# A change to a kernel

A Trainium2 kernel in raw Bass. Each change is traced through the code before it is run; then its result is given, and at the end why.

## The inputs

From the reference program:

~~~python
kernel_name = 'mk_decoder_preln_d4_seqx_r8_3357f6'
~~~

The reference program's inputs, by name, type and shape:

~~~text
x: float32 [8, 128, 128]
ctx_1024: float32 [8, 128, 128]
mask_BxSxS2_bf0: bool [8, 128, 128]
L0_attn_Wq: float32 [128, 1024]
L0_attn_Wkv: float32 [128, 64]
L0_attn_null_kv: float32 [64]
L0_attn_Wout: float32 [1024, 128]
L0_xattn_Wk: float32 [128, 128]
L0_xattn_bk: float32 [128]
L0_xattn_Wq: float32 [128, 128]
L0_xattn_bq: float32 [128]
L0_xattn_Wv: float32 [128, 128]
L0_xattn_bv: float32 [128]
L0_xattn_W1: float32 [128, 512]
L0_xattn_b1: float32 [512]
L0_xattn_W2: float32 [512, 128]
L0_xattn_b2: float32 [128]
L0_ffn_w_gate: float32 [512, 128]
L0_ffn_w_up: float32 [512, 128]
L0_ffn_w_down: float32 [128, 512]
L1_attn_in_proj_w: float32 [644, 128]
L1_attn_conv_w: float32 [384, 4]
L1_attn_conv_b: float32 [384]
L1_attn_init_states: float32 [4, 64, 64]
L1_attn_dt_bias: float32 [4]
L1_attn_A_log: float32 [4]
L1_attn_D: float32 [4]
L1_attn_norm_w: float32 [256]
L1_attn_out_proj_w: float32 [128, 256]
L1_xattn_wq_w: float32 [128, 128]
L1_xattn_wq_b: float32 [128]
L1_xattn_wk_w: float32 [128, 128]
L1_xattn_wk_b: float32 [128]
L1_xattn_wv_w: float32 [128, 128]
L1_xattn_wv_b: float32 [128]
L1_xattn_wo_w: float32 [128, 128]
L1_xattn_wo_b: float32 [128]
L1_ffn_router_scale: float32 [128]
L1_ffn_router_w: float32 [128, 8]
L1_ffn_gating_w: float32 [8, 2, 256, 128]
L1_ffn_linear_w: float32 [8, 256, 128]
L1_ffn_per_expert_scale: float32 [8]
L2_attn_Wq: float32 [128, 768]
L2_attn_Wk: float32 [128, 768]
L2_attn_Wv: float32 [128, 1536]
L2_attn_Wg: float32 [128, 1536]
L2_attn_Wo: float32 [1536, 128]
L2_attn_conv_q: float32 [768, 4]
L2_attn_conv_k: float32 [768, 4]
L2_attn_conv_v: float32 [1536, 4]
L2_attn_Wgk: float32 [128, 12]
L2_attn_Wb: float32 [128, 12]
L2_attn_b_b: float32 [12]
L2_attn_A_log: float32 [12]
L2_attn_dt_bias: float32 [12]
L2_attn_g_norm_weight: float32 [128]
L2_xattn_w_q: float32 [128, 128]
L2_xattn_b_q: float32 [128]
L2_xattn_w_k: float32 [128, 128]
L2_xattn_b_k: float32 [128]
L2_xattn_w_v: float32 [128, 128]
L2_xattn_b_v: float32 [128]
L2_xattn_w_o: float32 [128, 128]
L2_xattn_b_o: float32 [128]
L2_ffn_router_w: float32 [64, 128]
L2_ffn_correction_bias: float32 [64]
L2_ffn_up_w: float32 [64, 128, 64]
L2_ffn_down_w: float32 [64, 64, 128]
L2_ffn_shared_up_w: float32 [128, 256]
L2_ffn_shared_down_w: float32 [256, 128]
L3_attn_w_r: float32 [128, 128]
L3_attn_w_k: float32 [128, 128]
L3_attn_w_v: float32 [128, 128]
L3_attn_w_g: float32 [128, 128]
L3_attn_w_o: float32 [128, 128]
L3_attn_time_maa_k: float32 [128]
L3_attn_time_maa_v: float32 [128]
L3_attn_time_maa_r: float32 [128]
L3_attn_time_maa_g: float32 [128]
L3_attn_time_decay: float32 [16]
L3_attn_time_faaaa: float32 [16]
L3_attn_ln_g: float32 [128]
L3_attn_ln_b: float32 [128]
L3_xattn_Wq: float32 [128, 128]
L3_xattn_Wk: float32 [128, 128]
L3_xattn_Wv: float32 [128, 128]
L3_xattn_Wo: float32 [128, 128]
L3_ffn_W1: float32 [8, 128, 512]
L3_ffn_b1: float32 [8, 512]
L3_ffn_W2: float32 [8, 512, 128]
L3_ffn_b2: float32 [8, 128]
L3_ffn_Wr: float32 [128, 8]
L3_ffn_br: float32 [8]
~~~

## The kernel

This version passes the check below. Parts that the changes do not touch are left out, as marked.

~~~python
import numpy as np
import concourse.bass as bass
from concourse import mybir
F32 = mybir.dt.float32
BF16 = mybir.dt.bfloat16
U8 = mybir.dt.uint8
ALU = mybir.AluOpType
ACT = mybir.ActivationFunctionType
X = mybir.AxisListType.X
B, T, D = 8, 128, 128
H, HD = 16, 8
TOK = B * T
HALF = 512
# ... lines 14 to 21 left out
def pipeline(engine, step, per, lag, units=None):
# ... lines 23 to 31 left out
def has_unit(i, r, back, per, units=None):
    units = B // 2 * per if units is None else units
    return not isinstance(i, int) or 0 <= per * i + r - back < units
class Stage:
# ... lines 36 to 43 left out
    def sb(self, name, shape, dtype=F32):
        return self.nc.alloc_sbuf_tensor(f"{self.name}_{name}", shape, dtype)
    def sem(self, name):
        return self.nc.alloc_semaphore(f"{self.name}_{name}")
class Pack:
    def __init__(self, tile, places, loaded):
        self.tile, self.places, self.loaded = tile, places, loaded
    def __getitem__(self, name):
        at, rows, cols = self.places[name]
# ... lines 53 to 55 left out
def bc(ap, axis, n):
    a = ap.unsqueeze(axis)
    shape = list(a.shape)
    shape[axis] = n
    return a.to_broadcast(shape)
def rows_of(ap, n):
    return ap.rearrange("p (a b) -> p a b", a=n)
def layer_norm(nc, g, st, loads, awaited):
    norm = Norm(nc, g, st, name="first_")
# ... lines 65 to 91 left out
def turn_context(nc, g, loads):
    with Stage(nc, "context") as st:
        ctx = st.sb("ctx", [T, B, D])
        loaded, turned = st.sem("loaded"), st.sem("turned")
# ... lines 96 to 132 left out
class Norm:
    def __init__(self, nc, g, st, ahead=False, name="norm_"):
        self.nc, self.g = nc, g
        name = "ahead_" if ahead else name
        (self.var_ready, self.rstd_ready, self.h_ready, self.turned, self.hT_kept) = (
            st.sem(name + s) for s in ("var_ready", "rstd_ready", "h_ready", "turned", "hT_kept"))
        self.stats, self.moments, self.var, self.rstd, self.power = g.norm_scratch
        self.rooted, self.scaled, self.kept = 0, 0, 0
# ... lines 141 to 144 left out
    def take_moments(self, dve, half, eps=1e-5):
# ... lines 146 to 156 left out
    def invert(self, pool, half):
        if half < self.rooted:
            return
        b = slice(4 * half, 4 * half + 4)
        pool.wait_ge(self.var_ready, half + 1 - self.rooted)
        self.nc.gpsimd.tensor_tensor(self.rstd[:, b], self.var[:, b], self.power[:, b], ALU.pow).then_inc(self.rstd_ready, 1)
# ... lines 163 to 171 left out
    def turn(self, pe, half, bank):
        if half < self.kept:
            return
        for j in range(4):
            if half >= self.scaled:
                pe.wait_ge(self.h_ready, 4 * (half - self.scaled) + j + 1)
            last = self.nc.tensor.transpose(bank[:, j * T:(j + 1) * T], self.g.h[:, 4 * half + j, :], self.g.ident)
        last.then_inc(self.turned, 1)
# ... lines 180 to 182 left out
    def keep(self, act, half, bank):
        if half < self.kept:
            return
        self.await_turned(act, half)
        self.nc.scalar.activation(self.g.hT[:, half * HALF:(half + 1) * HALF], bank[:], ACT.Copy).then_inc(self.hT_kept, 1)
# ... lines 188 to 190 left out
def multi_query_attention(nc, g, w, st):
    NH, DH, Q = 16, 64, 4
    UNITS = B * NH // Q
    SCALE = DH ** -0.5
    W = T + 2
    norm, ahead = Norm(nc, g, st), Norm(nc, g, st, ahead=True)
    qT, kvT, kv = st.sb("qT", [128, NH // 2, TOK]), st.sb("kvT", [128, B, W]), st.sb("kv", [T, B, DH])
    causal, null_wide = st.sb("causal", [T, W], BF16), st.sb("null_wide", [128, T])
    top, shift, sums, inv = (st.sb(s, [T, 4, Q]) for s in ("top", "shift", "sums", "inv"))
    p, pT, oT = st.sb("p", [T, 4, Q, W]), st.sb("pT", [T, 3, Q * T]), st.sb("oT", [128, 4, 2 * T])
    (made, kept_act, kept_dve, null_ready, null_done, scored, shifted, exped, inverted, normed, turned, pT_kept_act,
     pT_kept_dve, mixed, oT_kept, projected, added) = (
        st.sem(s) for s in ("made", "kept_act", "kept_dve", "null_ready", "null_done", "scored", "shifted", "exped",
                            "inverted", "normed", "turned", "pT_kept_act", "pT_kept_dve", "mixed", "oT_kept",
                            "projected", "added"))
    bank = g.bank
    tps, oT_bank, out_bank = bank[6], bank[7][:, 0:2 * T], bank[7][:, 2 * T:3 * T]
# ... lines 208 to 213 left out
    def part(i):
# ... lines 215 to 222 left out
    def queries(i):
        j, half = (Q0.index(i), 0) if i in Q0 else (Q1.index(i), 1)
        return qT[:, j, half * HALF:(half + 1) * HALF]
    def keys(half):
# ... lines 227 to 230 left out
    with nc.Block() as block:
# ... lines 232 to 252 left out
        def _(pe):
# ... lines 254 to 267 left out
            def scores(s):
# ... lines 269 to 281 left out
                for a in range(2):
                    nc.tensor.matmul(bank[k + a][:, 0:2 * W], g.ident_bf[:], bc(causal[:], 1, 2), start=True, stop=False,
                                     skip_group_check=True)
                for j in range(2):
                    for a in range(2):
                        last = nc.tensor.matmul(bank[k + a][:, j * W:(j + 1) * W],
                                                qT[64 * a:64 * a + 64, 2 * q + j, n * T:(n + 1) * T],
                                                kvT[64 * a:64 * a + 64, n, :], start=False, stop=True,
                                                skip_group_check=True)
                last.then_inc(scored, 1)
            def turn(m):
                pe.wait_ge(normed, m + 1)
                if m >= 1:
                    await_pT(pe, m - 1)
                for i in range(Q):
                    last = nc.tensor.transpose(tps[:, i * T:(i + 1) * T], p[:, m % 4, i, 0:T], g.ident)
                last.then_inc(turned, 1)
            def mix(m):
# ... lines 300 to 308 left out
            def project(h):
                pe.wait_ge(oT_kept, min(2 * h + 3, UNITS))
                if h >= 1:
                    pe.wait_ge(added, h)
                for m in (2 * h, 2 * h + 1):
                    for j in range(2):
                        pair = 2 * (m % 4) + j
                        last = nc.tensor.matmul(out_bank, oT[:, m % 4, j * T:(j + 1) * T],
                                                w["wout"][:, pair * D:(pair + 1) * D],
                                                start=(m % 2 == 0 and j == 0), stop=(m % 2 == 1 and j == 1))
                last.then_inc(projected, 1)
# ... lines 320 to 357 left out
        def _(act):
# ... lines 359 to 364 left out
            def weigh(s):
                act.wait_ge(shifted, s + 1)
                if s >= 4:
                    act.wait_ge(turned, s - 3)
                k = 2 * (s % 3)
                for a in range(2):
                    for j in range(2):
                        i = 2 * a + j
                        last = nc.scalar.activation(p[:, s % 4, i, 0:T + 1], bank[k + a][:, j * W:j * W + T + 1], ACT.Exp,
                                                    bias=shift[:, s % 4, i:i + 1], scale=SCALE,
                                                    accum_out=sums[:, s % 4, i:i + 1])
                last.then_inc(exped, 1)
# ... lines 377 to 401 left out
        def _(dve):
# ... lines 403 to 408 left out
            def keep_values(i, half):
                dve.wait_ge(made, MADE.index(i) + 1)
                nc.vector.tensor_tensor(kv[:, 4 * half:4 * half + 4, :], rows_of(part(i)[:, 0:4 * DH], 4),
                                        bc(w["null_row"][:, 0:DH], 1, 4), ALU.subtract).then_inc(kept_dve, 1)
            def find_shift(s):
# ... lines 414 to 416 left out
                nc.vector.tensor_scalar(shift[:, s % 4, :], top[:, s % 4, :], -SCALE, None, ALU.mult).then_inc(shifted, 1)
            def invert(m):
                dve.wait_ge(exped, m + 1)
                nc.vector.reciprocal(inv[:, m % 4, :], sums[:, m % 4, :]).then_inc(inverted, 1)
            def keep_turned(m):
                dve.wait_ge(turned, m + 1)
                if m >= 3:
                    dve.wait_ge(mixed, m - 2)
                nc.vector.tensor_copy(pT[:, m % 3, :], tps[:]).then_inc(pT_kept_dve, 1)
            def keep_mixed(m):
                dve.wait_ge(mixed, m + 1)
                if m >= 4:
                    dve.wait_ge(projected, (m - 4) // 2 + 1)
                nc.vector.tensor_copy(oT[:, m % 4, :], oT_bank).then_inc(oT_kept, 1)
            def add(h):
                dve.wait_ge(projected, h + 1)
                nc.vector.tensor_tensor(g.x[:, h // 2, :], g.x[:, h // 2, :], out_bank, ALU.add).then_inc(added, 1)
# ... lines 434 to 443 left out
            keep_values(VAL0, 0)
# ... lines 445 to 448 left out
            invert(0)
            keep_keys(KV1, 1)
            keep_queries(Q1[1])
            keep_queries(Q1[3])
            invert(1)
            keep_queries(Q1[5])
            keep_queries(Q1[7])
            keep_values(VAL1, 1)
            for s in range(2, UNITS + 6):
                if s % 2 == 1 and 0 <= s - 7:
                    add((s - 7) // 2)
                if s % 2 == 0 and 0 <= s - 3 < UNITS:
                    keep_turned(s - 3)
                if s < UNITS:
                    find_shift(s)
                if 2 <= s - 1 < UNITS:
                    invert(s - 1)
                if 0 <= s - 4 < UNITS:
                    keep_mixed(s - 4)
                if s == 24:
                    dve.drain()
                    ahead.take_moments(dve, 0)
                if s == 29:
                    dve.wait_ge(norm.turned, 2)
# ... lines 473 to 505 stand in the diff
            start_loads(sp, st.loads, [])
        @block.gpsimd
        def _(pool):
            if mask_source is not None:
                pool.wait_ge(g.mask_loaded, 16)
                nc.gpsimd.tensor_scalar(mask_source[0][:], mask_source[1][:], NEG, None, ALU.mult).then_inc(mask_ready, 1)
# ... lines 512 to 537 stand in the diff
                nc.tensor.matmul(k_bank[half][:], w["wk"], half_of(keys_from, half), start=True, stop=True).then_inc(k_made, 1)
            def make_values(half):
                nc.tensor.matmul(v_bank[half][:], g.ident, bc(w["bv"], 1, 4), start=True, stop=False, skip_group_check=True)
                for j in range(4):
                    b = 4 * half + j
                    last = nc.tensor.matmul(v_bank[half][:, j * D:(j + 1) * D], g.ctxT[:, b * T:(b + 1) * T], w["wv"],
                                            start=False, stop=True, skip_group_check=True)
                last.then_inc(v_made, 1)
# ... lines 546 to 610 stand in the diff
            if not keys_here:
                make_keys(0)
            if norm.scaled and not norm.kept:
                norm.turn(pe, 0, hT_bank[0])
            make_values(0)
            if not norm.scaled:
                norm.turn(pe, 0, hT_bank[0])
            if not norm.kept:
# ... lines 619 to 647 stand in the diff
                act.wait_ge(shift_ready, 1)
                act.wait_ge(k_made, 1)
                for r in range(4):
                    nc.scalar.activation(ks[:, r, 0:HALF], k_bank[0][:], ACT.Identity, bias=shift[:, r:r + 1],
                                         scale=g.in_group[:, r:r + 1]).then_inc(k_kept, 1)
            def keep_queries(half):
                act.wait_ge(q_made, half + 1)
                nc.scalar.activation(half_of(qT, half), q_bank[half][:], ACT.Identity, bias=w["bq"]).then_inc(q_kept, 1)
# ... lines 656 to 679 stand in the diff
                keep_keys()
            norm.keep(act, 0, hT_bank[0])
            if not norm.kept:
                keep_queries(0)
            if keys_here:
                keep_keys()
            keep_values(0)
            norm.keep(act, 1, hT_bank[1])
# ... lines 688 to 749 stand in the diff
        g.norm_scaled, g.norm_kept = 1, 1
    return oT, ks
def cross_attention(nc, g, w, st):
    small_head_attention(nc, g, w, st, HD ** -0.5, g.ctxT, out_weight=w["wo"])
def masked_cross_attention(nc, g, w, st):
    mask = st.sb("mask", [T, B, T], BF16)
    small_head_attention(nc, g, w, st, HD ** -0.5, g.ctxT, lambda n: mask[:, n, :], (mask, g.mask8), out_weight=w["wo"])
def attention_with_mlp(nc, g, w, st):
    NJ = 4
    bank = g.bank
    oT, hid = small_head_attention(nc, g, w, st, 1.0, g.hT, lambda n: g.shifted_bf[:, 0, :])
    up, kept, down = st.sem("up"), st.sem("kept"), st.sem("down")
    ahead = Norm(nc, g, st, ahead=True)
    ternary = TernaryWeights(nc, g, st)
    with nc.Block() as block:
        @block.gpsimd
        def _(pool):
            ahead.invert(pool, 0)
        @block.tensor
        def _(pe):
            for m in range(2 * NJ):
                j, half = m % NJ, m // NJ
# ... lines 772 to 775 left out
                nc.tensor.matmul(bank[m % 6][:], w["w1"][:, j * 128:(j + 1) * 128],
                                 oT[:, half * HALF:(half + 1) * HALF], start=True, stop=True).then_inc(up, 1)
# ... lines 778 to 789 left out
        def _(act):
            for m in range(2 * NJ):
                j, half = m % NJ, m // NJ
                act.wait_ge(up, m + 1)
                nc.scalar.activation(hid[:, j, half * HALF:(half + 1) * HALF], bank[m % 6][:], ACT.Gelu,
                                     bias=w["b1"][:, j:j + 1]).then_inc(kept, 1)
        @block.vector
        def _(dve):
            def add(half):
                b = slice(4 * half, 4 * half + 4)
                dve.wait_ge(down, half + 1)
                nc.vector.tensor_tensor(g.x[:, b, :], g.x[:, b, :], rows_of(bank[6 + half][:], 4), ALU.add)
# ... lines 802 to 825 left out
        self.nc.tensor.matmul(bank[:, 0:3], self.g.const["ones"], self.rowsum[:], start=True, stop=True).then_inc(self.means, 1)
# ... lines 827 to 839 left out
class SoftmaxRouter:
    E = 8
    def __init__(self, nc, g, w, st):
        self.nc, self.g, self.w = nc, g, w
        E = self.E
        self.combine = st.sb("combine", [T, B, E])
        self.logit, self.best, self.keep = st.sb("logit", [T, B, E]), st.sb("best", [T, B, 8]), st.sb("keep", [T, B, E])
        self.total, self.combT = st.sb("total", [T, B]), st.sb("combT", [E, TOK])
        self.made, self.centered, self.exped, self.routed, self.combine_turned, self.combT_kept, self.biases = (
            st.sem(s) for s in ("made", "centered", "exped", "routed", "combine_turned", "combT_kept", "biases"))
# ... lines 850 to 876 left out
        for half in range(2):
# ... lines 878 to 880 left out
    def vector(self, dve):
        nc, g, w, E = self.nc, self.g, self.w, self.E
        logit, best, keep, total = self.logit, self.best, self.keep, self.total
# ... lines 884 to 903 left out
        for half in range(2):
            b = slice(4 * half, 4 * half + 4)
            self.nc.vector.tensor_tensor(self.g.x[:, b, :], self.g.x[:, b, :], rows_of(self.g.bank[6 + half][:], 4), ALU.add)
class RenormedRouter:
    E = 8
    def __init__(self, nc, g, w, st):
        self.nc, self.g, self.w = nc, g, w
        E = self.E
# ... lines 912 to 914 left out
        self.logit, self.best, self.keep = st.sb("logit", [T, B, E]), st.sb("best", [T, B, 8]), st.sb("keep", [T, B, E])
        self.total, self.fix = st.sb("total", [T, B]), st.sb("fix", [T, B])
        self.power_set, self.squared, self.rms_ready, self.router_ready, self.made, self.centered, self.exped = (
            st.sem(s) for s in ("power_set", "squared", "rms_ready", "router_ready", "made", "centered", "exped"))
# ... lines 919 to 945 left out
    def vector(self, dve):
        nc, g, w, E = self.nc, self.g, self.w, self.E
        logit, best, keep, total, fix = self.logit, self.best, self.keep, self.total, self.fix
# ... lines 949 to 973 left out
class GroupedRouter:
    E, G, SCALE = 64, 8, 2.5
    def __init__(self, nc, g, w, st):
        self.nc, self.g, self.w = nc, g, w
        E, G = self.E, self.G
        self.combine = st.sb("combine", [T, B, E])
        self.score, self.biased, self.chosen, self.rest = (st.sb(s, [T, B, E]) for s in ("score", "biased", "chosen", "rest"))
# ... lines 981 to 986 left out
    def groups(self, t, half):
# ... lines 988 to 1001 left out
    def score_groups(self, dve, half):
        nc, G = self.nc, self.G
        score, biased, chosen, rest = (self.of(t, half) for t in (self.score, self.biased, self.chosen, self.rest))
# ... lines 1005 to 1020 left out
        nc, G = self.nc, self.G
# ... lines 1022 to 1037 left out
    def choose_experts(self, dve, half):
        nc = self.nc
        biased, rest, best = (self.of(t, half) for t in (self.biased, self.rest, self.best))
# ... lines 1041 to 1046 left out
    def weigh_experts(self, dve, half):
        nc = self.nc
        score, chosen, rest, combine = (self.of(t, half) for t in (self.score, self.chosen, self.rest, self.combine))
# ... lines 1050 to 1063 left out
def many_experts(nc, g, w, st):
    SHARED, TILES, AHEAD, BATCH, RING = 2, 32, 20, 4, 3
    PER_HALF = SHARED + TILES
    UNITS = 2 * PER_HALF
    norm, route = Norm(nc, g, st), GroupedRouter(nc, g, w, st)
    bank = g.bank
# ... lines 1070 to 1075 left out
        st.sem(s) for s in ("hidden", "relued", "squared", "weighed", "summed", "y_kept", "y_turned", "share_turned",
                            "share_kept", "share_written"))
# ... lines 1078 to 1080 left out
        half, j = k // PER_HALF, k % PER_HALF
        return half, j < SHARED, (TILES + j if j < SHARED else j - SHARED)
    def weighed_before(k):
        half, j = k // PER_HALF, k % PER_HALF
        return TILES * half + max(j - SHARED, 0)
    with nc.Block() as block:
# ... lines 1087 to 1196 left out
        def _(dve):
            def weigh(k):
                m = weighed_before(k)
                batch, j = m // BATCH, m % BATCH
                dve.wait_ge(squared, k + 1)
                if j == 0:
                    dve.wait_ge(share_loaded[batch % RING], 32 * (batch // RING + 1))
                nc.vector.tensor_tensor(a[:, k % AHEAD, :], a[:, k % AHEAD, :], share[:, batch % RING, j, :],
                                        ALU.mult).then_inc(weighed, 1)
# ... lines 1206 to 1232 left out
def gated_experts(nc, g, w, st):
    E, TILES = 8, 2
    norm, route = Norm(nc, g, st), RenormedRouter(nc, g, w, st)
    bank = g.bank
    act_out, aT = st.sb("act_out", [128, 2, TILES, HALF]), st.sb("aT", [128, 2, TILES, HALF])
    hidden, activated, gated, summed, added = (st.sem(s) for s in ("hidden", "activated", "gated", "summed", "added"))
# ... lines 1239 to 1309 left out
            def weigh(m):
                half, ex, u = unit(m)
                dve.wait_ge(summed, m + 1)
                dve.drain()
                for b in range(4):
                    seq = 4 * half + b
                    last = nc.vector.scalar_tensor_tensor(g.x[:, seq, :], out[u][:, b * D:(b + 1) * D],
                                                          route.combine[:, seq, ex:ex + 1], g.x[:, seq, :],
                                                          ALU.mult, ALU.add)
                last.then_inc(added, 1)
# ... lines 1320 to 1330 left out
def wide_experts(nc, g, w, st):
    E, TILES = 8, 4
    norm, route = Norm(nc, g, st), SoftmaxRouter(nc, g, w, st)
    bank = g.bank
    rows, shift = st.sb("rows", [E * TILES, 128]), st.sb("shift", [128, E * TILES])
    aT = st.sb("aT", [128, 2, TILES, HALF])
    rows_loaded, rows_turned, shift_kept, hidden, activated, summed, added = (
        st.sem(s) for s in ("rows_loaded", "rows_turned", "shift_kept", "hidden", "activated", "summed", "added"))
# ... lines 1339 to 1411 left out
            def weigh(m):
                half, ex, u = unit(m)
                dve.wait_ge(summed, m + 1)
                dve.drain()
                for b in range(4):
                    seq = 4 * half + b
                    last = nc.vector.scalar_tensor_tensor(g.x[:, seq, :], out[u][:, b * D:(b + 1) * D],
                                                          route.combine[:, seq, ex:ex + 1], g.x[:, seq, :],
                                                          ALU.mult, ALU.add)
                last.then_inc(added, 1)
# ... lines 1422 to 1431 left out
def ternary_ffn(nc, g, w, st):
    INNER, PAIRS = HALF, B // 2
    bank, wq, unit = g.bank, g.ternary_wq, g.ternary_unit
    norm, ahead = Norm(nc, g, st), Norm(nc, g, st, ahead=True)
    peak, inv = st.sb("peak", [T, B]), st.sb("inv", [T, B])
# ... lines 1437 to 1442 left out
    quantised, h_turned, hqT_kept, hidden, silu_ready, prod_ready, inverted, scaled, rounded, prod_turned, prodT_kept, made, added = (
        st.sem(s) for s in ("quantised", "h_turned", "hqT_kept", "hidden", "silu_ready", "prod_ready", "inverted", "scaled",
                            "rounded", "prod_turned", "prodT_kept", "made", "added"))
    gate, up, tps, out = bank[0:2], bank[2:4], g.bank_bf[4:6], bank[6:8]
# ... lines 1447 to 1483 left out
            def project(q):
                for u in range(2):
                    pe.wait_ge(prodT_kept, 2 * q + u + 1)
                    if q >= 1:
                        pe.wait_ge(added, 2 * q + u - 1)
                    for j in range(4):
                        last = nc.tensor.matmul(out[u][:, 0:D], prodT[:, u, j, :], wq[:, 2, j * D:(j + 1) * D],
                                                start=(j == 0), stop=(j == 3))
                    last.then_inc(made, 1)
# ... lines 1493 to 1575 left out
            def add(q):
                for n in (2 * q, 2 * q + 1):
                    dve.wait_ge(made, n + 1)
                    nc.vector.scalar_tensor_tensor(g.x[:, n, :], out[n % 2][:, 0:D], out_scale[:, n:n + 1], g.x[:, n, :],
                                                   ALU.mult, ALU.add).then_inc(added, 1)
# ... lines 1581 to 1602 left out
def time_mix(nc, g, w, st):
    bank = g.bank
    QUARTERS, PAIR, GROUP = B // 2, 2 * T, 4
    norm, ahead = Norm(nc, g, st), Norm(nc, g, st, ahead=True)
    hTp = st.sb("hTp", [D, B, T + 1])
    one_minus = st.sb("one_minus", [D, 4])
    own, earlier = st.sb("own", [D, 4, D]), st.sb("earlier", [D, 4, D])
    kT, gateT = st.sb("kT", [D, TOK]), st.sb("gateT", [D, TOK])
    rs, values = st.sb("rs", [D, GROUP, TOK]), st.sb("values", [T, B, H, 4 * HD])
    slots = values[:].rearrange("p b (j s) (t d) -> p b j (s t) d", s=4, d=HD)[:, :, :, 0::5, :]
# ... lines 1613 to 1618 left out
    root, step = st.sb("root", [T, 2 * H]), st.sb("step", [T, 2 * H])
# ... lines 1620 to 1625 left out
     var_ready, rstd_ready, rstd_turned, rstdT_kept, spread, scaled, gated, made, added) = (st.sem(x) for x in names)
    R, K, V, G = range(4)
    turn_bank, r_bank, k_bank, v_bank, g_bank = bank[0:2], (bank[2], bank[7]), (bank[3], bank[6]), (bank[4], bank[7]), bank[6:8]
    score, y_bank, c_bank, small_bank, last_bank = bank[0:4], bank[4], bank[5], bank[6], (bank[7], *bank[0:3])
# ... lines 1630 to 1688 left out
            def scores(n, tiles):
                if n % 4 == 0:
                    pe.wait_ge(r_kept, n // 4 + 1)
                    pe.wait_ge(k_kept, n // 4 + 1)
                for j in tiles:
                    if n >= 1:
                        pe.wait_ge(decayed, GROUP * (n - 1) + j + 1)
                    nc.tensor.matmul(score[j][:], kT[32 * j:32 * j + 32, n * T:(n + 1) * T],
                                     rs[32 * j:32 * j + 32, :, n * T:(n + 1) * T], start=True, stop=True).then_inc(scored, 1)
# ... lines 1698 to 1709 left out
            def center(q):
                if q >= 1:
                    pe.wait_ge(c_kept, q)
                pe.wait_ge(y_kept, q + 1)
                nc.tensor.matmul(c_bank[:, 0:PAIR], centering[:], yT[:, q % 2, :], start=True, stop=True).then_inc(c_made, 1)
# ... lines 1715 to 1736 left out
            def project(q):
                pe.wait_ge(gated, q + 1)
                for i in range(2):
                    last = nc.tensor.matmul(last_bank[q][:, PAIR + i * D:PAIR + (i + 1) * D], z[:, q % 2, i * T:(i + 1) * T], w["w_o"],
                                            start=True, stop=True)
                last.then_inc(made, 1)
# ... lines 1743 to 1811 left out
            def keep_values(half):
                act.wait_ge(cleared, half + 1)
                act.wait_ge(v_made, half + 1)
                nc.scalar.activation(slots[:, 4 * half:4 * half + 4].rearrange("p b j s d -> p (b j) s d"),
                                     v_bank[half][:].rearrange("p (m s d) -> p m s d", s=4, d=HD), ACT.Copy).then_inc(v_kept, 1)
# ... lines 1817 to 1919 left out
            def add(q):
                dve.wait_ge(made, q + 1)
                b = slice(2 * q, 2 * q + 2)
                nc.vector.tensor_tensor(g.x[:, b, :], g.x[:, b, :], rows_of(last_bank[q][:, PAIR:2 * PAIR], 2),
                                        ALU.add).then_inc(added, 1)
# ... lines 1925 to 1971 left out
def state_space(nc, g, w, st):
    norm = Norm(nc, g, st)
    NH, DH, DS, TAPS = 4, 64, 64, 4
    DI = NH * DH
    bank = g.bank
    raw = st.sb("raw", [128, 4, B, T + TAPS - 1])
# ... lines 1978 to 1981 left out
    rows = (128, 128, DS, DS)
    proj, raw_kept, convolved, z_made, z_kept, dt_made, pads_set, abs_ready, e_ready, u_ready, log_ready, rate_ready = (
        st.sem(x) for x in ("proj", "raw_kept", "convolved", "z_made", "z_kept", "dt_made", "pads_set", "abs_ready",
                            "e_ready", "u_ready", "log_ready", "rate_ready"))
# ... lines 1986 to 2084 left out
    staged, exponents, prods, decay_ready, pairs, summed, y_made, rms_ready, y_ready, y_turned, yT_kept, made, added = (
        st.sem(x) for x in ("staged", "exponents", "prods", "decay_ready", "pairs", "summed", "y_made", "rms_ready", "y_ready",
                            "y_turned", "yT_kept", "made", "added"))
    heads = lambda t: t.rearrange("p (h d) -> p h d", h=NH)
    mixed, seg, xps, yps, out = bank[0:2], bank[2:4], bank[4:6], bank[6], bank[7]
# ... lines 2090 to 2211 left out
def delta_rule(nc, g, w, st):
    norm, ahead = Norm(nc, g, st), Norm(nc, g, st, ahead=True)
    NH, DK, DV, TAPS, G, NB = 12, 64, 128, 4, 4, 32
# ... lines 2215 to 2217 left out
    bank, banks = g.bank, g.banks
    TILES = [M for M in range(8 * GROUPS) if M < 8 or M % 8 < 4]
# ... lines 2220 to 3254 left out
~~~

## The check

Each version is built for the chip and then run in the instruction-level simulator with its race detector on. The run must end, and the outputs must be finite and agree with the reference within bounds. A version can fail by a data race, a semaphore race, a deadlock, NaN or inf, wrong values, a read of memory that it has not written, or a refusal by the build. The simulator fills memory that was never written with NaN and refuses most reads of bytes that still belong to an earlier tile.

## Change 1, to the kernel above

~~~diff
--- before.py
+++ after.py
@@ -473,33 +473,38 @@
                     ahead.scale(dve, 0)
     g.norm_scaled, g.norm_kept = 1, 1
 def small_head_attention(nc, g, w, st, scale, keys_from, mask=None, mask_source=None, out_weight=None):
-    PAIRS = 2 * B
+    LAST = B + 3
+    G = 4
     carries = out_weight is not None
     norm = Norm(nc, g, st)
     ahead = Norm(nc, g, st, ahead=True) if carries else None
     ks, values = st.sb("ks", [128, 4, TOK]), st.sb("values", [T, B, H, 4 * HD])
-    shift, kT = st.sb("shift", [128, 4]), st.sb("kT", [128, HALF])
-    slots = values[:].rearrange("p b (j s) (t d) -> p b j (s t) d", s=4, d=HD)[:, :, :, 0::5, :]
+    shift, kT, minus = st.sb("shift", [128, 4]), st.sb("kT", [128, HALF]), st.sb("minus", [128, 4, T])
+    slots = values[:].rearrange("p b (j s) (t d) -> p (b j) (s t) d", s=2, d=HD)[:, :, 0::5, :]
+    counters = values[:].rearrange("p b (j s) d -> p (b j) (s d)", s=2)[:, :, 2 * HD::4 * HD + 1]
     qT, oT = st.sb("qT", [128, TOK]), st.sb("oT", [128, TOK])
-    top = st.sb("top", [T, 4, 4])
-    p, pT = st.sb("p", [T, 4, HALF]), st.sb("pT", [T, 2, 4, HALF])
-    raw, inv, inv_wide = st.sb("raw", [128, 2, 2, T]), st.sb("inv", [T, 2, H]), st.sb("inv_wide", [T, 2, H, HD])
-    (cleared, shift_ready, mask_ready, q_made, q_kept, k_made, k_kept, k_kept_too, kT_kept, v_made, v_kept, biased, scored,
-     centered, exped, turned, pT_kept, mixed, raw_kept, sums_turned, inverted, widened, spread, normed, projected, added) = (
-        st.sem(s) for s in ("cleared", "shift_ready", "mask_ready", "q_made", "q_kept", "k_made", "k_kept", "k_kept_too",
-                            "kT_kept", "v_made", "v_kept", "biased", "scored", "centered", "exped", "turned", "pT_kept",
-                            "mixed", "raw_kept", "sums_turned", "inverted", "widened", "spread", "normed", "projected",
-                            "added"))
+    top, topT = st.sb("top", [T, 128]), st.sb("topT", [128, T])
+    pT, raw = st.sb("pT", [T, 2, H, T]), st.sb("raw", [128, 2, T])
+    inv, o = st.sb("inv", [T, H // 2, 2]), st.sb("o", [T, H // 2, 2, HD])
+    masks = B if mask_source is not None else 1
+    maskT = st.sb("maskT", [T, masks, T], BF16) if mask is not None else None
+    (cleared, shift_ready, minus_ready, mask_ready, mask_turned, maskT_kept, q_made, q_kept, k_made, k_kept, k_kept_too,
+     kT_kept, v_made, v_kept, biased, scored, topped, top_turned, topT_kept, flipped, exped, mixed, raw_kept, turned,
+     normed, o_turned, oT_kept, projected, added) = (
+        st.sem(s) for s in ("cleared", "shift_ready", "minus_ready", "mask_ready", "mask_turned", "maskT_kept", "q_made",
+                            "q_kept", "k_made", "k_kept", "k_kept_too", "kT_kept", "v_made", "v_kept", "biased", "scored",
+                            "topped", "top_turned", "topT_kept", "flipped", "exped", "mixed", "raw_kept", "turned",
+                            "normed", "o_turned", "oT_kept", "projected", "added"))
     bank = g.bank
-    score, tps, mix = bank[0:4], bank[4:6], bank[6:8]
+    score, flip = bank[0:4], bank[4:8]
+    mix, o_bank, top_bank = bank[0], bank[1][:, 0:T], bank[3][:, 0:T]
+    turned_bank, out_bank = bank[4], bank[5][:, 0:D]
     hT_bank, q_bank, k_bank, v_bank = (bank[0], bank[4]), (bank[2], bank[5]), (bank[1], bank[6]), (bank[3], bank[7])
+    mask_bank = bank[6:8]
     keys_here = keys_from is g.hT
     last_bias = "bo" in w.places and out_weight is not None
     def half_of(t, half):
         return t[:, half * HALF:(half + 1) * HALF]
-    def mix_part(n, part):
-        return mix[n % 2][:, part * T:(part + 1) * T]
-    VALUES, SUMS, TURNED, SPREAD, PROJECTED = 0, 1, 2, 3, 0
     with nc.Block() as block:
         @block.sync
         def _(sp):
@@ -512,26 +517,25 @@
             pool.wait_ge(w.loaded, 16)
             nc.gpsimd.tensor_tensor(shift[:], g.in_group[:], w["bk"].to_broadcast([128, 4]), ALU.mult).then_inc(shift_ready, 1)
             for b in range(4):
-                last = nc.gpsimd.memset(values[:, b, :, :], 0.0)
-            last.then_inc(cleared, 1)
+                nc.gpsimd.memset(values[:, b, :, :], 0.0)
+            nc.gpsimd.memset(top[:], 0.0)
+            nc.gpsimd.tensor_scalar(minus[:], bc(g.in_group[:], 2, T), -1.0, None, ALU.mult).then_inc(minus_ready, 1)
+            pool.drain()
+            nc.gpsimd.memset(counters[:, 0:16, :], 1.0).then_inc(cleared, 1)
             norm.invert(pool, 0)
             norm.invert(pool, 1)
-            pool.wait_ge(norm.h_ready, 4 * (2 - norm.scaled))
             for b in range(4, B):
-                last = nc.gpsimd.memset(values[:, b, :, :], 0.0)
-            last.then_inc(cleared, 1)
+                nc.gpsimd.memset(values[:, b, :, :], 0.0)
+            pool.drain()
+            nc.gpsimd.memset(counters[:, 16:32, :], 1.0).then_inc(cleared, 1)
             pool.wait_ge(kT_kept, 1)
             nc.gpsimd.tensor_tensor(ks[:, :, HALF:TOK], bc(kT[:], 1, 4), bc(g.in_group[:], 2, HALF),
                                     ALU.mult).then_inc(k_kept_too, 1)
             if last_bias:
+                pool.wait_ge(norm.h_ready, 4 * (2 - norm.scaled))
                 nc.gpsimd.tensor_tensor(g.x[:], g.x[:], bc(w["bo"], 1, B), ALU.add).then_inc(biased, 1)
-            for n in range(B):
-                pool.wait_ge(inverted, n + 1)
-                if n >= 2:
-                    pool.wait_ge(spread, n - 1)
-                nc.gpsimd.tensor_copy(inv_wide[:, n % 2], bc(inv[:, n % 2, :], 2, HD)).then_inc(widened, 1)
-                if carries and n == 5:
-                    ahead.invert(pool, 0)
+            if carries:
+                ahead.invert(pool, 0)
         @block.tensor
         def _(pe):
             def make_keys(half):
@@ -546,65 +550,107 @@
             def make_queries(half):
                 norm.await_kept(pe, half)
                 nc.tensor.matmul(q_bank[half][:], w["wq"], half_of(g.hT, half), start=True, stop=True).then_inc(q_made, 1)
-            def scores(P):
-                n, pair = P // 2, P % 2
-                if P == 0:
+            def turn_mask():
+                if mask_source is not None:
+                    pe.wait_ge(mask_ready, 1)
+                for n in range(masks):
+                    last = nc.tensor.matmul(mask_bank[n // 4][:, n % 4 * T:(n % 4 + 1) * T], mask(n), g.ident_bf[:],
+                                            start=True, stop=True)
+                last.then_inc(mask_turned, 1)
+            def scores(n):
+                if n == 0:
                     pe.wait_ge(q_kept, 1)
                     pe.wait_ge(k_kept, 4)
-                if P == 1:
                     pe.wait_ge(v_kept, 1)
-                if n >= 1:
-                    pe.wait_ge(centered, 2 * (P - 2) + 2)
-                if P == 8:
+                    if mask is not None:
+                        pe.wait_ge(maskT_kept, 1)
+                if n == 4:
                     pe.wait_ge(q_kept, 2)
                     pe.wait_ge(k_kept_too, 1)
-                groups = (2 * pair, 2 * pair + 1)
+                if n >= 1:
+                    pe.wait_ge(topT_kept, n)
+                if n >= 3:
+                    pe.wait_ge(raw_kept, n - 2)
+                if n >= 4:
+                    pe.wait_ge(oT_kept, n - 3)
                 if mask is not None:
-                    if P == 0 and mask_source is not None:
-                        pe.wait_ge(mask_ready, 1)
-                    for i in groups:
-                        nc.tensor.matmul(score[i][:], g.ident_bf[:], bc(mask(n), 1, 4), start=True, stop=False)
-                for i in groups:
-                    last = nc.tensor.matmul(score[i][:], qT[32 * i:32 * i + 32, n * T:(n + 1) * T],
-                                            ks[32 * i:32 * i + 32, :, n * T:(n + 1) * T], start=mask is None, stop=True)
-                    last.then_inc(scored, 1)
-            def turn(P):
-                if P == 0:
-                    pe.wait_ge(q_kept, 2)
-                for e in range(2):
-                    m = 2 * P + e
-                    pe.wait_ge(exped, m + 1)
-                    if m >= 2:
-                        pe.wait_ge(pT_kept, m - 1)
-                    for s in range(4):
-                        last = nc.tensor.transpose(tps[e][:, s * T:(s + 1) * T], p[:, m % 4, s * T:(s + 1) * T], g.ident)
-                    last.then_inc(turned, 1)
+                    for step in range(G):
+                        for c in range(G):
+                            i = (c + step) % G
+                            keys = slice(32 * c, 32 * c + 32)
+                            nc.tensor.matmul(rows_of(score[i][:], 4)[:, :, keys], maskT[keys, n % masks, :],
+                                             bc(g.ident_bf[keys, keys], 1, 4), start=(step == 0), stop=False,
+                                             skip_group_check=True)
+                for i in range(G):
+                    rows = slice(32 * i, 32 * i + 32)
+                    nc.tensor.matmul(score[i][:], qT[rows, n * T:(n + 1) * T], ks[rows, :, n * T:(n + 1) * T],
+                                     start=mask is None, stop=True, skip_group_check=True).then_inc(scored, 1)
+            def flip_scores(n):
+                pe.wait_ge(topT_kept, n + 1)
+                if n == 0:
+                    pe.wait_ge(v_kept, 2)
+                    pe.wait_ge(minus_ready, 1)
+                if n >= 1:
+                    pe.wait_ge(exped, G * n)
+                if n >= 2:
+                    pe.wait_ge(normed, n - 1)
+                if n >= 3 and out_weight is not None:
+                    pe.wait_ge(added, n - 2)
+                if mask is not None:
+                    for step in range(G):
+                        for c in range(G):
+                            i = (c + step) % G
+                            queries = slice(32 * c, 32 * c + 32)
+                            nc.tensor.matmul(rows_of(flip[i][:], 4)[:, :, queries], mask(n)[queries, :],
+                                             bc(g.ident_bf[queries, queries], 1, 4), start=(step == 0), stop=False,
+                                             skip_group_check=True)
+                for r in range(4):
+                    for i in range(G):
+                        rows = slice(32 * i, 32 * i + 32)
+                        nc.tensor.matmul(flip[i][:, r * T:(r + 1) * T], ks[rows, r, n * T:(n + 1) * T],
+                                         qT[rows, n * T:(n + 1) * T], start=(mask is None and r == 0), stop=False,
+                                         skip_group_check=True)
+                for r in range(4):
+                    for i in range(G):
+                        rows = slice(32 * i, 32 * i + 32)
+                        last = nc.tensor.matmul(flip[i][:, r * T:(r + 1) * T], minus[rows, r, :], topT[rows, :],
+                                                start=False, stop=True, skip_group_check=True)
+                        if r == 3:
+                            last.then_inc(flipped, 1)
             def mix_values(n):
-                pe.wait_ge(pT_kept, 4 * n + 4)
-                if n == 0:
-                    pe.wait_ge(kT_kept, 1)
-                if n == 1:
-                    pe.wait_ge(v_kept, 2)
-                if n >= 2:
-                    pe.wait_ge(added if out_weight is not None else normed, n - 1)
-                for part, ones in ((VALUES, False), (SUMS, True)):
-                    for s in range(4):
+                pe.wait_ge(exped, G * (n + 1))
+                if n + 2 < B:
+                    pe.wait_ge(topped, G * (n + 2) + 1)
+                for R in range(2):
+                    for s in range(2):
                         for j in range(4):
-                            lhsT = g.ones_slots[:, s, :] if ones else values[:, n, 4 * j + s, :]
-                            last = nc.tensor.matmul(mix[n % 2][32 * j:32 * j + 32, part * T:(part + 1) * T], lhsT,
-                                                    pT[:, n % 2, j, s * T:(s + 1) * T], start=(s == 0), stop=(s == 3))
+                            h = 8 * R + 2 * j + s
+                            last = nc.tensor.matmul(mix[32 * j:32 * j + 32, R * T:(R + 1) * T], values[:, n, h, :],
+                                                    pT[:, n % 2, h, :], start=(s == 0), stop=(s == 1))
                 last.then_inc(mixed, 1)
-            def turn_sums(n):
+            def turn_out(n):
+                pe.wait_ge(normed, n + 1)
+                if n + 3 < B:
+                    pe.wait_ge(topped, G * (n + 3) + 2)
+                nc.tensor.transpose(o_bank, o[:].rearrange("p m s d -> p (m s d)"), g.ident).then_inc(o_turned, 1)
+            def turn_top(n):
+                pe.wait_ge(topped, G * (n + 1))
+                nc.tensor.transpose(top_bank, top[:], g.ident).then_inc(top_turned, 1)
+            def project(n):
+                pe.wait_ge(oT_kept, n + 1)
+                if n + 2 < B:
+                    pe.wait_ge(exped, G * (n + 2) + 2)
+                nc.tensor.matmul(out_bank, oT[:, n * T:(n + 1) * T], out_weight, start=True, stop=True).then_inc(projected, 1)
+            def turn_mixed(n):
                 pe.wait_ge(raw_kept, n + 1)
-                nc.tensor.transpose(mix_part(n, TURNED), raw[:, n % 2, 1, :], g.ident).then_inc(sums_turned, 1)
-            def spread_inverse(n):
-                pe.wait_ge(widened, n + 1)
-                nc.tensor.matmul(mix_part(n, SPREAD), inv_wide[:, n % 2].rearrange("p h d -> p (h d)"), g.ident,
-                                 start=True, stop=True).then_inc(spread, 1)
-            def project(n):
-                pe.wait_ge(normed, n + 1)
-                nc.tensor.matmul(mix_part(n, PROJECTED), oT[:, n * T:(n + 1) * T], out_weight,
-                                 start=True, stop=True).then_inc(projected, 1)
+                if n + 1 < B:
+                    pe.wait_ge(exped, G * (n + 1) + 1)
+                for R in range(2):
+                    last = nc.tensor.transpose(turned_bank[:, R * T:(R + 1) * T], raw[:, R, :], g.ident)
+                last.then_inc(turned, 1)
+            if mask is not None:
+                if mask_source is None:
+                    turn_mask()
             pe.wait_ge(w.loaded, 16)
             if norm.kept:
                 make_queries(0)
@@ -619,29 +665,31 @@
                 make_queries(0)
             if keys_here:
                 make_keys(0)
+            if mask_source is not None:
+                turn_mask()
             scores(0)
-            scores(1)
             norm.turn(pe, 1, hT_bank[1])
             make_queries(1)
             make_keys(1)
             make_values(1)
-            for P in range(PAIRS + 4):
-                n = P // 2
-                if P % 2 == 0 and 2 <= n <= B + 1:
-                    spread_inverse(n - 2)
-                if P % 2 == 0 and 1 <= n <= B:
-                    mix_values(n - 1)
-                if P % 2 == 1 and n - 2 >= 0 and out_weight is not None:
-                    project(n - 2)
-                if P % 2 == 1 and 1 <= n <= B:
-                    turn_sums(n - 1)
-                if P < PAIRS:
-                    turn(P)
-                if P + 2 < PAIRS:
-                    scores(P + 2)
-                if carries and P == PAIRS:
-                    pe.wait_ge(centered, 2 * (PAIRS - 2) + 2)
-                    ahead.turn(pe, 0, score[0])
+            turn_top(0)
+            for k in range(1, LAST):
+                if k < B:
+                    scores(k)
+                if 0 <= k - 1 < B:
+                    flip_scores(k - 1)
+                if 0 <= k - 2 < B:
+                    mix_values(k - 2)
+                if 0 <= k - 3 < B:
+                    turn_out(k - 3)
+                if k < B:
+                    turn_top(k)
+                if 0 <= k - 3 < B and out_weight is not None:
+                    project(k - 3)
+                if 0 <= k - 2 < B:
+                    turn_mixed(k - 2)
+                if carries and k == B:
+                    ahead.turn(pe, 0, score[2])
         @block.scalar
         def _(act):
             def keep_keys():
@@ -656,24 +704,21 @@
             def keep_values(half):
                 act.wait_ge(cleared, half + 1)
                 act.wait_ge(v_made, half + 1)
-                nc.scalar.activation(slots[:, 4 * half:4 * half + 4].rearrange("p b j s d -> p (b j) s d"),
-                                     v_bank[half][:].rearrange("p (m s d) -> p m s d", s=4, d=HD), ACT.Copy).then_inc(v_kept, 1)
-            def weigh(P):
-                for m in (2 * P, 2 * P + 1):
-                    act.wait_ge(centered, m + 1)
-                    nc.scalar.activation(p[:, m % 4, :], p[:, m % 4, :], ACT.Exp, scale=scale).then_inc(exped, 1)
-            def keep(P):
-                n = P // 2
-                if P % 2 == 0 and n >= 2:
+                nc.scalar.activation(slots[:, 32 * half:32 * half + 32], v_bank[half][:].rearrange("p (m s d) -> p m s d", s=2, d=HD),
+                                     ACT.Copy).then_inc(v_kept, 1)
+            def weigh(n, banks):
+                if n >= 2:
                     act.wait_ge(mixed, n - 1)
-                for e in range(2):
-                    act.wait_ge(turned, 2 * P + e + 1)
-                    nc.scalar.activation(pT[:, n % 2, 2 * (P % 2) + e, :], tps[e][:], ACT.Copy).then_inc(pT_kept, 1)
+                for i in banks:
+                    act.wait_ge(flipped, G * n + i + 1)
+                    nc.scalar.activation(pT[:, n % 2, 4 * i:4 * i + 4, :], rows_of(flip[i][:], 4), ACT.Exp,
+                                         scale=scale).then_inc(exped, 1)
+            def keep_out(n):
+                act.wait_ge(o_turned, n + 1)
+                nc.scalar.activation(oT[:, n * T:(n + 1) * T], o_bank, ACT.Copy).then_inc(oT_kept, 1)
             def keep_raw(n):
                 act.wait_ge(mixed, n + 1)
-                if n >= 2:
-                    act.wait_ge(normed, n - 1)
-                nc.scalar.activation(raw[:, n % 2, :, :], rows_of(mix[n % 2][:, 0:2 * T], 2), ACT.Copy).then_inc(raw_kept, 1)
+                nc.scalar.activation(raw[:], rows_of(mix[:, 0:2 * T], 2), ACT.Copy).then_inc(raw_kept, 1)
             if norm.kept:
                 keep_queries(0)
             if not keys_here:
@@ -688,62 +733,70 @@
             keep_queries(1)
             act.wait_ge(k_made, 2)
             nc.scalar.activation(kT[:], k_bank[1][:], ACT.Identity, bias=w["bk"]).then_inc(kT_kept, 1)
-            for P in range(PAIRS + 1):
-                if P < PAIRS:
-                    weigh(P)
-                if P == 1:
-                    keep_values(1)
-                if P % 2 == 0 and P >= 2:
-                    keep_raw(P // 2 - 1)
-                if P < PAIRS:
-                    keep(P)
-                if carries and P == PAIRS:
-                    ahead.keep(act, 0, score[0])
+            keep_values(1)
+            for k in range(1, LAST):
+                if 0 <= k - 1 < B:
+                    weigh(k - 1, (0, 1))
+                if 0 <= k - 3 < B:
+                    keep_out(k - 3)
+                if 0 <= k - 2 < B:
+                    keep_raw(k - 2)
+                if 0 <= k - 1 < B:
+                    weigh(k - 1, (2, 3))
+                if carries and k == B:
+                    ahead.keep(act, 0, score[2])
         @block.vector
         def _(dve):
-            def center(P):
-                groups = (2 * (P % 2), 2 * (P % 2) + 1)
-                for e, i in enumerate(groups):
-                    dve.wait_ge(scored, 2 * P + e + 1)
-                    nc.vector.tensor_reduce(top[:, i, :], rows_of(score[i][:], 4), X, ALU.max)
+            def keep_mask():
+                dve.wait_ge(mask_turned, 1)
+                for m in range(0, masks, 4):
+                    cols = min(4, masks - m) * T
+                    last = nc.vector.tensor_copy(maskT[:, m:min(m + 4, masks), :].rearrange("p m q -> p (m q)"),
+                                                 mask_bank[m // 4][:, 0:cols])
+                last.then_inc(maskT_kept, 1)
+            def find_top(n):
+                if n >= 1:
+                    dve.wait_ge(top_turned, n)
+                for i in range(G):
+                    dve.wait_ge(scored, G * n + i + 1)
+                    nc.vector.tensor_reduce(top[:, 32 * i:32 * i + 32:HD], rows_of(score[i][:], 4), X,
+                                            ALU.max).then_inc(topped, 1)
+            def keep_top(n):
+                dve.wait_ge(top_turned, n + 1)
+                nc.vector.tensor_copy(topT[:], top_bank).then_inc(topT_kept, 1)
+            def normalise(n):
+                dve.wait_ge(turned, n + 1)
+                heads = rows_of(turned_bank[:, 0:2 * T], H // 2)
+                nc.vector.reciprocal(inv[:], heads[:, :, 2 * HD:2 * HD + 2])
                 dve.drain()
-                for e, i in enumerate(groups):
-                    if P >= 2:
-                        dve.wait_ge(turned, 2 * (P - 2) + e + 1)
-                    nc.vector.tensor_tensor(rows_of(p[:, i, :], 4), rows_of(score[i][:], 4), bc(top[:, i, :], 2, T),
-                                            ALU.subtract).then_inc(centered, 1)
-            def invert(n):
-                dve.wait_ge(sums_turned, n + 1)
-                if n >= 2:
-                    dve.wait_ge(widened, n - 1)
-                nc.vector.reciprocal(inv[:, n % 2, :], rows_of(mix_part(n, TURNED), H)[:, :, 0]).then_inc(inverted, 1)
-            def normalise(n):
-                dve.wait_ge(spread, n + 1)
-                nc.vector.tensor_tensor(oT[:, n * T:(n + 1) * T], raw[:, n % 2, 0, :], mix_part(n, SPREAD),
-                                        ALU.mult).then_inc(normed, 1)
+                nc.vector.tensor_tensor(o[:], heads[:, :, 0:2 * HD].rearrange("p m (s d) -> p m s d", s=2),
+                                        bc(inv[:], 3, HD), ALU.mult).then_inc(normed, 1)
             def add(n):
                 if n == 0 and last_bias:
                     dve.wait_ge(biased, 1)
                 dve.wait_ge(projected, n + 1)
-                nc.vector.tensor_tensor(g.x[:, n, :], g.x[:, n, :], mix_part(n, PROJECTED), ALU.add).then_inc(added, 1)
+                nc.vector.tensor_tensor(g.x[:, n, :], g.x[:, n, :], out_bank, ALU.add).then_inc(added, 1)
+            if mask is not None and mask_source is None:
+                keep_mask()
             norm.take_moments(dve, 0)
             norm.take_moments(dve, 1)
             norm.scale(dve, 0)
             norm.scale(dve, 1)
-            for P in range(PAIRS + 4):
-                n = P // 2
-                if P < PAIRS:
-                    center(P)
-                if P % 2 == 1 and n - 2 >= 0 and out_weight is not None:
-                    add(n - 2)
-                if P % 2 == 1 and 1 <= n <= B:
-                    invert(n - 1)
-                if P % 2 == 0 and 2 <= n <= B + 1:
-                    normalise(n - 2)
-                if carries and P == 11:
+            if mask_source is not None:
+                keep_mask()
+            dve.wait_ge(minus_ready, 1)
+            for k in range(LAST):
+                if k < B:
+                    find_top(k)
+                    keep_top(k)
+                if 0 <= k - 3 < B and out_weight is not None:
+                    add(k - 3)
+                if 0 <= k - 2 < B:
+                    normalise(k - 2)
+                if carries and k == 7:
                     dve.drain()
                     ahead.take_moments(dve, 0)
-                if carries and P == 14:
+                if carries and k == 8:
                     norm.await_turned(dve, 1)
                     ahead.scale(dve, 0)
     if carries:
~~~

### Trace

1. Hunks in order.
   - Setup: `p`, `inv_wide` and the spread path go. New buffers are `minus`, `topT`, `o` and `maskT`; `top` becomes [T,128], `raw` loses its ring, and `slots` and `counters` are views of `values` with s=2. Banks: score 0-3, flip 4-7, mix 0, o 1, top 3, turned 4, out 5, mask 6-7.
   - Pool: clears `values`, `top`; fills `minus`; writes ones to `counters`; the inverse-widening loop goes.
   - PE: mask turned once, scores, flipped scores, values with counter columns, transposes of top, mix and out.
   - ACT: `keep_values` on the new `slots`, `weigh` writes `pT` directly, `keep_out`, `keep_raw`.
   - DVE: `find_top`, `keep_top`, `normalise`, `add`, driven by k.

2. `slots` geometry. `values` is [128, 8, 16, 32]. With s=2 the heads split as j=8, so (b j) has 64 entries of 64 floats. (s t) has 8 entries and `0::5` picks 0 and 5: head s=0 at columns 0-7, head s=1 at columns 8-15. ACT writes `slots[:, 32 * half:32 * half + 32]`, that is four batches of eight pairs, and `v_bank` splits 512 = 32·2·8. The shapes agree.

3. `counters` geometry. The slice `2 * HD::4 * HD + 1` over 64 floats starts at 16 with step 33: 16 and 49, which are column 16 of the even head and column 17 of the odd head. `normalise` reads `heads[:, :, 2 * HD:2 * HD + 2]`, columns 16 and 17, so the columns agree.

4. Which batches receive ones? `counters` also has 64 entries in (b j), eight per batch. `nc.gpsimd.memset(counters[:, 0:16, :], 1.0)` covers entries 0-15: batches 0 and 1. `counters[:, 16:32, :]` covers batches 2 and 3. Entries 32-63, batches 4-7, are never set to one. Does anything else write columns 16 and 17 there? `nc.gpsimd.memset(values[:, b, :, :], 0.0)` for b in 4..7 writes zeros, and `slots` touches columns 0-15 only. The counters of batches 4-7 therefore stay 0.0.

5. Following that to n=4. `mix_values(4)` uses `values[:, n, h, :]` as stationary; rows 16 and 17 of every 32-row group are the sum over keys of 0 times `pT`, which is 0. `keep_raw(4)` copies them, `turn_mixed(4)` transposes them, and `nc.vector.reciprocal(inv[:], ...)` takes 1/0. `inv` becomes inf, and multiplying the finite value sums gives inf (or NaN where a sum is zero). `o` goes through `turn_out(4)`, then into `oT` and the output.

6. Are batches 2 and 3 sound? Their ones arrive with the second `cleared`. `flip_scores(0)` waits `v_kept` 2, and `keep_values(1)` waits `cleared` 2, so `mix_values(2)` follows. The concurrent ACT write of half 0 touches columns 0-15, disjoint from 16 and 17. Within Pool, `pool.drain()` separates zeros from ones. No race there.

7. Is a failure met sooner, in the build or by a race? Bank 0: `mix_values(n)` waits `topped` ≥ 4(n+2)+1, and `scores(n)` waits `raw_kept` n-2; at n=3 that is 1, the copy of mix 0. Bank 1: `turn_out(n)` waits `topped` 4(n+3)+2, while `scores(4)` waits `oT_kept` 1. Bank 3: `scores(n)` waits `topT_kept` n. Bank 4: `turn_mixed(n)` waits `exped` 4(n+1)+1, and `flip_scores(n)` waits `normed` n-1. Bank 5: `project(n)` waits `exped` 4(n+2)+2, and `flip_scores(n)` waits `added` n-2. These cover the middle trips.

8. The tail. At k=8 `project(5)` still waits `exped` 30. At k=9 `mix_values(7)` follows `turn_mixed(6)`, which waited `raw_kept` 7. `turn_out(5)` at k=8 has no scores wait beside it, and without `out_weight` no projection wait either; it waits `normed` 6, which follows `keep_raw(5)`, issued on ACT after `keep_out(4)`. ACT is a strict FIFO per the Trainium skill's TensorE page, so the reuse of bank 1 follows its reader.

9. Single buffers. `raw`: `keep_raw(n)` waits `mixed` n+1, a PE increment after `turn_mixed(n-1)`. `topT`: `keep_top(n)` waits `top_turned` n+1, after `flip_scores(n-1)` on PE, whose matmuls complete in program order. `top`: `find_top(n)` waits `top_turned` n. `o`: `normalise(n)` waits `turned` n+1, after `turn_out(n-1)`. `pT`: `weigh(n)` waits `mixed` n-1.

10. Accumulation bits. In `flip[i]` without a mask, r=0 has start and clears the whole bank; the later r find clear bits and overwrite, and the `minus` matmuls then add, as the Trainium skill's PSUM page describes. With a mask, step 0 starts each bank once and the other row tiles fill disjoint columns. At any one step the four row tiles address four banks; whether tiles of successive steps could meet in a bank is left to the issue order, since consecutive writes to one bank are several matmuls apart. This is not certain trouble.

11. Deadlock? PE at k needs `normed` k-2 in `flip_scores(k-1)`, produced by DVE at trip k-1 after `turn_mixed(k-3)`. `turn_mixed(k-2)` needs `exped` 4(k-1)+1, from `weigh(k-1, (0, 1))`, which needs only `mixed` k-2. At k=8 `ahead.turn` sits after `turn_mixed(6)`, which frees `normalise(6)` and then `ahead.scale`. No cycle appears.

12. Removed wait: `norm.h_ready` moves from before the second clear to before the bias add on `g.x`. The memsets of `values` do not touch `x` or `h`, so it is not needed there. SBUF shrinks overall with `p` and `inv_wide` gone.

13. Weighing. Steps 4 and 5 give a fault certain on every schedule: the denominators of batches 4-7 are exactly zero, so the reciprocal is infinite. Nothing in steps 6-12 shows an earlier certain stop; the row-tile question in step 10 is only possible. The forecast is inf or NaN, first at `normalise(4)`.

Verdict before the run: it produces NaN or inf (chance of passing: 3 in 100).

### Result

The version failed with a data race.

~~~text
PsumBankConflict: PSUM bank conflict (core 0): PE WRITE(banks) and the earlier PE WRITE(banks) both use PSUM bank 1, partitions 0-31, and nothing orders them: the earlier instruction is PE instruction #512 and engine PE is only synchronized with PE instructions through #510. PSUM collision: two Tensor Engine matmuls from different row tiles (stationary operands at SBUF partitions 32 and 0, tiling mode 32x128) write the same PSUM bank quadrant (partitions 0-127 and 0-127) without ordering. The PE array runs different row tiles of one tiling mode concurrently; on trn2 this is NRT error 1004 (PSUM_COLLISION) at 4 or more fp32 columns per matmul and silently wrong sums at 1-2 columns.
Prior Instruction I-1731 :  PE Matmult out=[dt.float32@banks_set+544:[[4096, 128], [128, 4], [1, 32]]] in=[dt.bfloat16@ident_bf_set+4128:[[128, 32], [0, 4], [1, 32]], dt.bfloat16@L0_xattn_maskT_set+4096:[[128, 32], [1, 128]]] start_tensor_calc=True stop_tensor_calc=False tile_size=(32, 128) tile_position=(32, 0) 
Current Instruction I-1734 :  PE Matmult out=[dt.float32@banks_set+512:[[4096, 128], [128, 4], [1, 32]]] in=[dt.bfloat16@ident_bf_set:[[128, 32], [0, 4], [1, 32]], dt.bfloat16@L0_xattn_maskT_set:[[128, 32], [1, 128]]] start_tensor_calc=False stop_tensor_calc=False tile_size=(32, 128) tile_position=(0, 0) 
~~~

## Trying a fix

Prior I-1731 has its stationary operand at `maskT` partition 32 (`tile_position=(32, 0)`) and writes bank 1; current I-1734 starts at partition 0 (`(0, 0)`) and writes bank 1 too. In `scores`, `i = (c + step) % G` gives I-1731 as step 0, c=1 and I-1734 as step 1, c=0, three matmuls later. Trace step 10 left such meetings to issue order; row tiles of one mode have none between them. The change's mask loop causes this, and the `mask(n)[queries, :]` loop in `flip_scores` repeats it. Each bank needs all 128 mask rows, so one full-height matmul per bank supplies them; afterwards only row tile i touches bank i. Separately, trace step 4's counters need ones in all 64 entries: 0:32 and 32:64.

~~~diff
--- before.py
+++ after.py
@@ -522,5 +522,5 @@
             nc.gpsimd.tensor_scalar(minus[:], bc(g.in_group[:], 2, T), -1.0, None, ALU.mult).then_inc(minus_ready, 1)
             pool.drain()
-            nc.gpsimd.memset(counters[:, 0:16, :], 1.0).then_inc(cleared, 1)
+            nc.gpsimd.memset(counters[:, 0:32, :], 1.0).then_inc(cleared, 1)
             norm.invert(pool, 0)
             norm.invert(pool, 1)
@@ -528,5 +528,5 @@
                 nc.gpsimd.memset(values[:, b, :, :], 0.0)
             pool.drain()
-            nc.gpsimd.memset(counters[:, 16:32, :], 1.0).then_inc(cleared, 1)
+            nc.gpsimd.memset(counters[:, 32:64, :], 1.0).then_inc(cleared, 1)
             pool.wait_ge(kT_kept, 1)
             nc.gpsimd.tensor_tensor(ks[:, :, HALF:TOK], bc(kT[:], 1, 4), bc(g.in_group[:], 2, HALF),
@@ -575,11 +575,7 @@
                     pe.wait_ge(oT_kept, n - 3)
                 if mask is not None:
-                    for step in range(G):
-                        for c in range(G):
-                            i = (c + step) % G
-                            keys = slice(32 * c, 32 * c + 32)
-                            nc.tensor.matmul(rows_of(score[i][:], 4)[:, :, keys], maskT[keys, n % masks, :],
-                                             bc(g.ident_bf[keys, keys], 1, 4), start=(step == 0), stop=False,
-                                             skip_group_check=True)
+                    for i in range(G):
+                        nc.tensor.matmul(score[i][:], maskT[:, n % masks, :], bc(g.ident_bf[:], 1, 4),
+                                         start=True, stop=False, skip_group_check=True)
                 for i in range(G):
                     rows = slice(32 * i, 32 * i + 32)
@@ -598,11 +594,7 @@
                     pe.wait_ge(added, n - 2)
                 if mask is not None:
-                    for step in range(G):
-                        for c in range(G):
-                            i = (c + step) % G
-                            queries = slice(32 * c, 32 * c + 32)
-                            nc.tensor.matmul(rows_of(flip[i][:], 4)[:, :, queries], mask(n)[queries, :],
-                                             bc(g.ident_bf[queries, queries], 1, 4), start=(step == 0), stop=False,
-                                             skip_group_check=True)
+                    for i in range(G):
+                        nc.tensor.matmul(flip[i][:], mask(n), bc(g.ident_bf[:], 1, 4),
+                                         start=True, stop=False, skip_group_check=True)
                 for r in range(4):
                     for i in range(G):
~~~

The full-height products give mask[q, k] in `score` and its transpose in `flip`, each 512 columns in one bank, with `start=True` clearing it once. The earlier kernel likewise put a full mask matmul before row-tile scores. Later matmuls keep row tile i on bank i. The counter ranges now match `cleared` 1 and 2, so no zero denominator remains. The remaining risk is another fault in the rewritten schedule that the first stop hid. Chance of passing: 80 in 100.

The patched version passed the check.

The pass confirms that the whole patch meets the check; it was not run on a chip. It is a cure: one full-height matmul replaces each bank's rotated tiles in `scores` and in `flip_scores`. It gives up the change's 32-row mask tiles and keeps `maskT`. No run tested the `flip_scores` hunk or the two `counters` hunks alone, and the inf that those counters would give was never seen. The words of the try that row tiles of one mode have no issue order between them go too far: they issue in order, but that order does not keep them from running at the same time.

## Why change 1 failed

What decides is the PSUM skill page's rule: row tiles of one tiling mode must not write one bank × quadrant unordered, and disjoint columns do not help. Before the change, `score[i]` took one 128-row mask matmul, `g.ident_bf[:]` against `bc(mask(n), 1, 4)`, and then row tile `i` alone.

By that page's measurement a chip could report error 1004 here: 4 × 32 = 128 columns per matmul is above its threshold. How far these two overlap in time was not run.

For the counters, every entry whose reciprocal is taken needs its ones: 8 batches of 8 pairs make 64 entries, and 0:32 with 32:64 covers them.

The trace in hindsight. Step 10 reached the place and excused it: "consecutive writes to one bank are several matmuls apart". It called the collision "not certain trouble"; the disjoint columns that it noted settle the accumulation bits, not the collision. Distance in issue order does not keep two row tiles from running at the same time. Listing (step, `c`, bank) shows the repeated bank with no `wait_ge` in the loop. Step 13 then ranked the pair as merely possible and forecast inf or NaN. Step 7 checked each bank's reuse between stages, not among the matmuls of one stage. Step 11 is also wrong that `weigh(k-1, (0, 1))` needs only `mixed` k-2: it waits for `flipped` too, which `flip_scores(k-1)` increments earlier on PE in the same trip, so this wait adds no cycle.

The counter fault of steps 4 and 5 is real by the arithmetic, but it lies later than `scores`, so the run stopped before it.

To carry over. When a change makes matmuls use several row tiles, list for each PSUM bank and 32-partition quadrant which row tiles write it; two different ones of one tiling mode with nothing that orders them can collide, even with disjoint columns and other matmuls in between.
